# A change to a kernel

A Trainium2 kernel in raw Bass. Each change is traced through the code before it is run; then its result is given, and at the end why.

## The inputs

From the reference program:

~~~python
kernel_name = 'mk_prb_d1_jaxref_r4_6e888b'
~~~

The reference program's inputs, by name, type and shape:

~~~text
L0_attn_x: float32 [8, 1024, 256]
L0_attn_Wq: float32 [256, 256]
L0_attn_bq: float32 [256]
L0_attn_Wk: float32 [256, 256]
L0_attn_bk: float32 [256]
L0_attn_Wv: float32 [256, 256]
L0_attn_bv: float32 [256]
L0_attn_Wo: float32 [256, 256]
L0_attn_bo: float32 [256]
L0_ffn_Wg: float32 [256, 8]
L0_ffn_W1: float32 [8, 256, 352]
L0_ffn_W2: float32 [8, 256, 352]
L0_ffn_W3: float32 [8, 352, 256]
L0_ffn_Ws1: float32 [256, 704]
L0_ffn_Ws2: float32 [256, 704]
L0_ffn_Ws3: float32 [704, 256]
~~~

## The kernel

This version passes the check below. Parts that the changes do not touch are left out, as marked.

~~~python
from contextlib import ExitStack
import numpy as np
import concourse.bass as bass
from concourse import mybir
F32 = mybir.dt.float32
F32R = mybir.dt.float32r
I32 = mybir.dt.int32
ALU = mybir.AluOpType
ACT = mybir.ActivationFunctionType
AX = mybir.AxisListType
P = 128
NB, S, D = 8, 1024, 256
N = NB * S
NH, HD = 16, 16
NE, HE = 8, 352
HC = ((0, 128), (128, 128), (256, 96))
GT = 512
NG = N // GT
NT = N // P
BT = 256
NBLK = (2 * N - NE) // BT + NE
NSLOT = NBLK * BT
NCMP = N // BT
NPAIR = NB * NH // 2
NUP = 3 * NBLK
RAW = 4 * HE + 3 * D
W2_AT, W3_AT = 2 * HE, 4 * HE
PIECES = ((0, W2_AT), (W2_AT, W3_AT), (W3_AT, RAW))
SCALE = float(HD) ** -0.5
EPS = 1e-5
AHEAD = 64
FIRST = 5
# ... lines 33 to 42 stand in the diff
SCAT_AT = 26
SEMS = (
    "c_ident c_bor c_wq c_wk c_wv c_w c_ali c_one c_pad c_r x0 x1 x2 x3 xn0 xn1 xn2 qh0 qh1 ql0 ql1 vs0 vs1 op0 op1 op2 op3 md0 md1 mx0 mx1 "
    "vst asd sdw asb ox0 ox1 zero wd xg0 xg1 sc0 sc1 wb0 wb1 wb2 xs0 xs1 xs2 xs3 yr0 yr1 xr0 xr1 oro ga0 ga1 ga2 ga3 res "
    "xt qkmm vmm mxmm smm pv rtmm sct gmm up down sdn "
    "wsplh woh xh qkh vev exp acc1 rte wsh sch sg hh yev och "
    "wspll bq wol st ag ve norm xl qkl mxred m16 mtr rcp rt rtm rtd rtw rts rtp rtc wslv scl hf hl ocl s1 gf fin "
    "nhalf rstd lgc vad pad vcp ones zmem mng mnh mnl nrm wslp xb ya"
).split()
class Turn:
    def __init__(self, e, sem):
        self.e, self.sem, self.seen = e, sem, {}
    def wait_ge(self, name, value):
        if value > self.seen.get(name, 0):
            self.seen[name] = value
            self.e.wait_ge(self.sem[name], value)
class Order:
    def run(self):
# ... lines 61 to 63 left out
        for half in range(2):
            self.norm(0, half)
        self.split_weights()
        self.columns(0)
        self.stats(1, 0)
        self.stats(1, 1)
        self.split_wo()
        self.pad(0)
        self.stats(2, 0)
        for half in range(2):
            self.norm(1, half)
        self.stats(2, 1)
        n = 0
        rows0 = 0
        for g in range(NG):
            if g + 3 < NG:
                self.stats(g + 3, 0)
            if g + 2 < NG:
                self.norm(g + 2, 0)
            if 0 < g and g + 1 < NG:
                self.columns(g + 1)
# ... lines 85 to 91 stand in the diff
                    self.project_v(g, o - 4)
                if o == 4 and g == 0:
                    self.columns(1)
                if o == 1 and g + 2 < NG:
                    self.norm(g + 2, 1)
                if o == 3 and g + 3 < NG:
# ... lines 98 to 107 stand in the diff
            if rows0 == 1:
                self.place_rows(0)
            if rows0 or n >= 36:
                rows0 += 1
                if rows0 == 1:
                    self.max_rows(0)
            for r in range(4):
# ... lines 115 to 121 stand in the diff
                self.gather_weights(s // 8 - NPAIR + 5)
                self.load_slots(s // 8 - NPAIR + 5)
            if s == 8 * NPAIR - 8:
                self.load_slots(3)
            if s >= 8 * NPAIR - 8 and s % 8 in (2, 4, 6):
                self.split_block(0, s % 8 // 2 - 1)
        self.slot_columns(0)
        for s in range(8 * NPAIR, 8 * NPAIR + 2):
            n = self.attention(s, n)
        self.block_up(0, 0)
        self.split_block(1, 0)
        for b in range(NBLK):
            if b:
                self.block_up(b, 0)
            if b < NBLK - 1:
                self.slot_columns(b + 1)
            self.block_up(b, 1)
            if b == 0:
                self.heads(NPAIR - 1, 1)
# ... lines 141 to 149 left out
            if b < 2:
                self.heads(NPAIR - 1, b + 2)
# ... lines 152 to 162 left out
        for g in range(NG + 1):
            if 0 < g < NG:
# ... lines 165 to 167 left out
            if g < NG:
                self.shared_up(g, 0, 1)
                self.o_columns(g)
                self.shared_up(g, 0, 2)
            if 1 <= g < NG:
                self.load_res(g)
                for j in range(4):
                    self.gather_rows(g, j)
            if g < NG:
                if g + 1 < NG:
                    self.load_o(g + 1)
                self.shared_up(g, 1, 0)
                if g + 1 < NG:
                    self.group_columns(g + 1)
                self.shared_up(g, 1, 1)
                self.shared_up(g, 1, 2)
                if g + 2 < NG:
                    self.load_rows(g + 2)
        self.end()
# ... lines 187 to 195 stand in the diff
                elif c == "u":
                    if n < 32 * NPAIR:
# ... lines 198 to 213 stand in the diff
        if s % 2 and s // 2 < NBLK:
            self.clear_slots(s // 2, 32 * r + 4 * kc)
        g, half = divmod(r - SCAT_AT, 2)
        if 0 <= g < NG and kc % 2:
            self.scatter_rows(g, 4 * half + kc // 2, 32 * r + 4 * kc)
        if kc == 3 and half == 0 and 0 <= g + 1 < NG:
            self.load_group(g + 1)
        if r % 8 in (3, 5) and r < NPAIR - 8:
            if kc == 1:
                self.load_v(r // 8 + 1, r % 8 // 4)
            elif kc == 7:
                self.spread_v(r // 8 + 1, r % 8 // 4)
        if s % 4 == 3:
            self.route(s // 4)
        return n
    def next_pair(self, r):
        if r >= 1:
            self.heads(r - 1, 0)
# ... lines 232 to 238 stand in the diff
    def begin(self): pass
    def stats(self, g, half): pass
    def split_weights(self): pass
    def norm(self, g, half): pass
    def columns(self, g): pass
    def split_wo(self): pass
    def pad(self, i): pass
    def ones_rows(self): pass
    def project_qk(self, g, o): pass
    def project_v(self, g, j): pass
    def store_qk(self, g): pass
    def finish_v(self, g): pass
    def max_unit(self, n, bank=None): pass
    def max_rows(self, r): pass
    def place_rows(self, r): pass
    def load_v(self, b, f): pass
    def spread_v(self, b, f): pass
    def load_pair(self, r, i): pass
    def begin_heads(self): pass
    def scores(self, r, kc, hh, half): pass
    def values(self, r, kc, v): pass
# ... lines 260 to 274 left out
    def load_res(self, g): pass
    def shared_up(self, g, x, hc): pass
    def shared_down(self, g): pass
    def gather_rows(self, g, j): pass
    def o_columns(self, g): pass
    def end(self): pass
class Ring(Order):
    def __init__(self):
        self.turns = []
        self.run()
    def max_unit(self, n, bank=None):
        if bank is None:
            self.turns.append(("max", n))
    def route(self, i):
        if i == 15:
            self.turns += [("count", 0), ("count", 1)]
    def bank(self, what, i):
# ... lines 292 to 297 stand in the diff
    ctx = ExitStack()
    with ctx:
        sem = {n: ctx.enter_context(nc.semaphore("s_" + n)) for n in SEMS}
        def sbuf(stack, name, shape, dt=F32):
            return stack.enter_context(nc.sbuf_tensor(name, shape, dt))
        def dram(name, shape):
            return nc.dram_tensor(name, shape, F32).ap()
        ps = ctx.enter_context(nc.psum_tensor("ps", [P, 8, 512], F32))
        Xn = dram("Xn", [N, D])
        QKh = dram("QKh", [2 * D, N])
        QKl = dram("QKl", [2 * D, N])
        Vd = dram("Vd", [N, D])
        Alid = dram("Alid", [2, NH, 2, S])
        Oned = dram("Oned", [4, 4 * S])
        Wd = dram("Wd", [(NE + 2) * P, RAW])
        Xs = dram("Xs", [NSLOT, D])
        Ys = dram("Ys", [NSLOT, D])
        OTd = dram("OTd", [NPAIR, P, GT])
# ... lines 316 to 327 left out
        bor = sbuf(ctx, "bor", [P, D])
        Lg = sbuf(ctx, "Lg", [P, NT, NE])
        prob = sbuf(ctx, "prob", [P, 2, NT])
        slot = sbuf(ctx, "slot", [P, 2, NT], I32)
        widx = sbuf(ctx, "widx", [P, NBLK], I32)
        vst = sbuf(ctx, "vst", [P, 4, D])
        mx = sbuf(ctx, "mx", [P, 2, 2, 8, 2])
        m16 = sbuf(ctx, "m16", [P, 2, 2, 8])
        mneg = sbuf(ctx, "mneg", [P, 2, 2, 2, 8])
        mT = sbuf(ctx, "mT", [P, 2, 32])
        xr = sbuf(ctx, "xr", [P, 2, 4, D])
        OPS = sbuf(ctx, "OPS", [P, 12 * S], F32R)
        QO = OPS[:, 0:4 * S].rearrange("p (k n) -> p k n", k=4)
        KO = OPS[:, 4 * S:8 * S].rearrange("p (k n) -> p k n", k=4)
        VB = sbuf(ctx, "VB", [P, 8 * S])
        vb = VB[:, :].rearrange("p (b c n) -> p b c n", b=2, c=8)
        A = ExitStack()
# ... lines 345 to 351 stand in the diff
        xt = sbuf(A, "xt", [P, 4, 4, D])
        stats = sbuf(A, "stats", [P, 2, 4, 6])
        mv = sbuf(A, "mv", [P, 2, 4, 2])
        veps = sbuf(A, "veps", [P, 2, 4])
        rstd = sbuf(A, "rstd", [P, 2, 4])
        xn = sbuf(A, "xn", [P, 3, 4, D])
# ... lines 358 to 363 stand in the diff
        pta = sbuf(B, "pta", [P, NPT // 2, S])
        WRb = [sbuf(B, f"WR{i}", [P, RAW]) for i in range(3)]
        WB0 = sbuf(B, "WB0", [P, 2 * RAW], F32R)
        accs = sbuf(B, "accs", [P, 2, GT])
        asum = sbuf(B, "asum", [P, GT])
        sq = sbuf(B, "sq", [P, HD])
        mone = sbuf(B, "mone", [P, HD])
        sbuf(B, "spare", [P, 2 * S - 3 * GT - 2 * HD])
        ptb = sbuf(B, "ptb", [P, NPT // 2, S])
        zero = sbuf(B, "zero", [P, D])
        rt = {n: sbuf(B, "r_" + n, [P, NT, NE]) for n in ("eq", "o1", "o2", "t", "pa", "pb")}
        rt["rk"] = rt["eq"]
        rs = {n: sbuf(B, "r_" + n, [P, NT]) for n in ("m1", "m2", "r", "s")}
        cnt = {n: sbuf(B, "r_" + n, [P, NE]) for n in ("nb", "ia", "ib", "base")}
        cmpn = rt["t"][:, :, :].rearrange("p n e -> p (n e)")[:, 0:NE * NCMP].rearrange("p (e j) -> p e j", e=NE)
        cmpb = sbuf(B, "cmpb", [P, NBLK, NE])
        bex = sbuf(B, "bex", [P, NBLK])
# ... lines 381 to 388 left out
        WB = [sbuf(C, "WB0c", [P, 2 * RAW], F32R)]
# ... lines 390 to 392 left out
        CH = OPS[:, 8192:10240].rearrange("p (b c n) -> p b c n", b=2, c=2)
        CL = OPS[:, 10240:12288].rearrange("p (b c n) -> p b c n", b=2, c=2)
# ... lines 395 to 403 left out
        ring = Ring()
# ... lines 405 to 409 left out
        def over_tiles(a):
            return a.rearrange("p (u e) -> p u e", u=1).broadcast_to([P, NT, NE])
        def over_experts(a):
            return a.rearrange("p (n u) -> p n u", u=1).broadcast_to([P, NT, NE])
        def projections_over(w):
            w.wait_ge("lgc", NG)
            w.wait_ge("vmm", 4 * NG)
            w.wait_ge("wol", 1)
            for k in range(2):
                w.wait_ge(f"qh{k}", 16 * NG // 2)
                w.wait_ge(f"ql{k}", 16 * NG // 2)
                w.wait_ge(f"vs{k}", 16 * NG // 2)
            for k in range(3):
                w.wait_ge(f"xn{k}", 16 * len(range(k, NG, 3)))
        def attention_over(w):
            for k in range(2):
                w.wait_ge(f"ox{k}", 16 * NPAIR // 2)
            w.wait_ge("acc1", NPAIR)
            w.wait_ge("vcp", 2 * NB)
        class Tensor(Order):
            def __init__(self, e):
                self.e, self.w = e, Turn(e, sem)
            def mm(self, o, l, r, start, stop):
                return self.e.matmul(o, l, r, start=start, stop=stop)
            def mm3(self, o, ks, start=True, stop=True):
                n = 3 * len(ks)
                i = 0
                for lh, ll, rh, rl in ks:
                    for l, r in ((ll, rh), (lh, rl), (lh, rh)):
                        last = self.mm(o, l, r, start and i == 0, stop and i == n - 1)
                        i += 1
                return last
            def turn(self, o, in_):
# ... lines 443 to 456 stand in the diff
                if i >= 3 and o < 4:
                    self.w.wait_ge("qkh", 4 * g + o + 1)
                    self.w.wait_ge("qkl", 4 * g + o + 1)
                elif i >= 3:
                    self.w.wait_ge("vev", 4 * g + o - 3)
                return 4 + i % 3
            def project_qk(self, g, o):
                k, c0 = g % 2, (o % 2) * P
                self.w.wait_ge("xh", g + 1)
                self.w.wait_ge("xl", g + 1)
                self.w.wait_ge("wspll", 3)
                bank = self.project_bank(8 * g + o)
                self.mm3(ps[:, bank, :], [(Wqk["h"][:, o // 2, c, c0:c0 + P], Wqk["l"][:, o // 2, c, c0:c0 + P],
# ... lines 470 to 476 stand in the diff
            def ring_bank(self, what, i):
                at = ring.turns.index((what, i))
                if at >= 4:
                    was, j = ring.turns[at - 4]
                    if was == "max":
                        self.w.wait_ge("mxred", j + 1)
# ... lines 483 to 501 stand in the diff
                k, h0, n = r % 4, 64 * hh, 32 * r + 4 * kc + 2 * hh + half
                self.w.wait_ge(f"op{k}", 256 * (r // 4 + 1))
                self.w.wait_ge(f"mx{r % 2}", 32 * (r // 2 + 1))
# ... lines 505 to 510 stand in the diff
            def values(self, r, kc, v):
                b, j = divmod(r, NH // 2)
                for c in range(kc, kc + 2):
                    at = slice(max(CUTS[v] - GT * (c - kc), 0), min(CUTS[v + 1] - GT * (c - kc), GT))
                    if at.start >= at.stop:
                        continue
                    n = 16 * r + 2 * c
                    self.w.wait_ge("exp", 2 * n + 4)
# ... lines 519 to 526 stand in the diff
                            done = self.mm(ps[32 * g4:32 * g4 + 32, 3, at],
                                           vb[:, b % 2, c, 32 * (2 * j + hh):32 * (2 * j + hh) + 32],
                                           pt(n + hh)[:, half * GT:(half + 1) * GT][:, at], c == 0 and v == 0,
                                           c == 7 and v == 2)
                    if at.stop == GT:
                        done.then_inc(sem["pv"], 1)
            def route(self, i):
                if i != 15:
                    return
                flat = rt["eq"][:, :, :].rearrange("p n e -> p (n e)")
                self.w.wait_ge("rtm", 1)
                self.w.wait_ge("c_r", 32)
                self.w.wait_ge("ones", 1)
                b0 = self.ring_bank("count", 0)
                self.mm(ps[:, b0, :], tri[:, :], flat, True, True)
                b1 = self.ring_bank("count", 1)
                self.mm(ps[:, b1, :], onesm[:, :], flat, True, True).then_inc(sem["rtmm"], 1)
            def slot_columns(self, b):
                k = b % 2
                self.w.wait_ge(f"xs{b % 4}", 16 * (b // 4 + 1))
                if b < 2:
                    self.w.wait_ge("exp", 32 * NPAIR)
                self.w.wait_ge("sch", b - 1)
                self.w.wait_ge("scl", b - 1)
                for c in range(2):
                    for j in range(2):
                        q = self.turn(ps[:, k, (2 * c + j) * P:(2 * c + j + 1) * P], xslot(b)[:, j, c * P:(c + 1) * P])
                q.then_inc(sem["sct"], 1)
            def operands(self, xh, xl, wt, at, hn):
                return [(wt[:, at + c * HE:at + c * HE + hn], wt[:, RAW + at + c * HE:RAW + at + c * HE + hn],
                         xh[:, c, :], xl[:, c, :]) for c in range(2)]
            def block_up(self, b, hc):
                h0, hn = HC[hc]
                n = 3 * b + hc
                bank, wt = 2 + n % 4, WB[b % 3]
                xh, xl = CH[:, b % 2, :, 0:BT], CL[:, b % 2, :, 0:BT]
# ... lines 563 to 566 left out
                if n < 4:
                    self.w.wait_ge("exp", 32 * NPAIR)
                    self.w.wait_ge("acc1", NPAIR)
                    self.w.wait_ge("mxred", 32 * NPAIR)
                self.w.wait_ge("hf", n - 3)
                self.mm3(ps[0:hn, bank, 0:BT], self.operands(xh, xl, wt, h0, hn))
                self.mm3(ps[0:hn, bank, BT:2 * BT], self.operands(xh, xl, wt, W2_AT + h0, hn)).then_inc(sem["up"], 1)
            def block_down(self, b):
                bank, wt = 6 + b % 2, WB[b % 3]
                self.w.wait_ge("wslv", 2 * b + 2)
                if b < 2:
                    self.w.wait_ge("mxred", 32 * NPAIR)
                self.w.wait_ge("yev", b - 1)
                for j in range(2):
                    ks = []
                    for hc in range(3):
                        n, hn, a = 3 * b + hc, HC[hc][1], W3_AT + hc * D
                        self.w.wait_ge("hh", n + 1)
# ... lines 585 to 587 left out
                    q = self.mm3(ps[:, bank, j * D:(j + 1) * D], ks)
                q.then_inc(sem["down"], 1)
            def group_columns(self, g):
# ... lines 591 to 596 left out
                for c in range(2):
                    for j in range(4):
                        q = self.turn(ps[:, c, j * P:(j + 1) * P], xr[:, b % 2, j, c * P:(c + 1) * P])
                q.then_inc(sem["sct"], 1)
            def shared_up(self, g, x, hc):
# ... lines 602 to 611 left out
                self.mm3(ps[0:hn, banks[0], :], self.operands(CH[:, k, :, :], CL[:, k, :, :], wt, h0, hn)
                         ).then_inc(sem["gmm"], 1)
                self.w.wait_ge("hf", n - 1)
                self.mm3(ps[0:hn, banks[1], :], self.operands(CH[:, k, :, :], CL[:, k, :, :], wt, W2_AT + h0, hn)
                         ).then_inc(sem["up"], 1)
            def shared_down(self, g):
# ... lines 618 to 622 left out
                for j in range(4):
                    col = slice(j * P, (j + 1) * P)
                    self.mm3(ps[:, 6 + j // 2, (j % 2) * D:(j % 2) * D + D],
                             [(OH[:, c, col], OL[:, c, col], WoH[:, c, :], WoL[:, c, :]) for c in range(2)],
                             j % 2 == 0, False)
                for j in range(4):
                    col = slice(j * P, (j + 1) * P)
                    ks = []
                    for x in range(2):
                        wt = WB[(NBLK + x) % 3]
                        for hc in range(3):
                            n, hn, a = up_index(g, x, hc), HC[hc][1], W3_AT + hc * D
                            self.w.wait_ge("hh", n + 1)
# ... lines 636 to 638 left out
                    self.mm3(ps[:, 6 + j // 2, (j % 2) * D:(j % 2) * D + D], ks, False, j % 2 == 1
                             ).then_inc(sem["sdn"], 1)
        class Scalar(Order):
            def __init__(self, e):
                self.e, self.w = e, Turn(e, sem)
            def begin(self):
                e = self.e
                e.dma_start(Wst[:, 0, :, :], rows(t["Wq"])).then_inc(sem["c_wq"], 16)
                e.dma_start(Wst[:, 1, :, :], rows(t["Wk"])).then_inc(sem["c_wk"], 16)
                e.dma_start(Wvst[:, :, 0:D], rows(t["Wv"])).then_inc(sem["c_wv"], 16)
                e.dma_start(Wvst[:, :, D:D + NE], rows(t["Wg"])).then_inc(sem["c_wv"], 16)
            def split_weights(self):
                e = self.e
                self.w.wait_ge("c_wq", 16)
                e.activation(Wqk["h"][:, 0, :, :], Wst[:, 0, :, :], ACT.Copy, scale=SCALE).then_inc(sem["wsplh"], 1)
                self.w.wait_ge("c_wk", 16)
                e.copy(Wqk["h"][:, 1, :, :], Wst[:, 1, :, :]).then_inc(sem["wsplh"], 1)
                self.w.wait_ge("c_wv", 32)
                e.copy(Wv["h"][:, :, :], Wvst[:, :, :]).then_inc(sem["wsplh"], 1)
            def split_wo(self):
# ... lines 659 to 668 stand in the diff
                self.w.wait_ge("wol", 1)
                self.w.wait_ge(f"qh{k}", 16 * (g // 2))
                self.w.wait_ge(f"ql{k}", 16 * (g // 2))
                self.w.wait_ge("qkmm", 4 * g + o + 1)
# ... lines 673 to 686 stand in the diff
            def values(self, r, kc, v):
                if kc == 6 and v == 2:
                    projections_over(self.w)
                    self.w.wait_ge(f"ox{r % 2}", 16 * (r // 2))
                    self.w.wait_ge("pv", 8 * (r + 1))
                    self.e.copy(accs[:, r % 2, :], ps[:, 3, :]).then_inc(sem["acc1"], 1)
            def route(self, i):
                if i == 11:
                    self.w.wait_ge("rtd", 1)
                    self.e.activation(rs["s"][:, :], rs["s"][:, :], ACT.Exp).then_inc(sem["rte"], 1)
            def split_block(self, b, i):
                if b > NBLK + 1:
                    return
                lo, hi = PIECES[i]
                self.w.wait_ge(f"wb{b % 3}", 16 * (b // 3 + 1))
                self.w.wait_ge("down", b - 2)
                if b in (1, 2):
                    self.w.wait_ge("acc1", NPAIR)
                    self.w.wait_ge("zero", 16 * NBLK)
                    self.w.wait_ge("wd", 80 * (NE + 2))
                self.e.copy(WB[b % 3][:, lo:hi], WR[b % 3][:, lo:hi]).then_inc(sem["wsh"], 1)
            def slot_columns(self, b):
# ... lines 709 to 711 left out
                self.e.copy(CH[:, k, :, 0:BT], ps[:, k, :].rearrange("p (c n) -> p c n", c=2)).then_inc(sem["sch"], 1)
            def block_up(self, b, hc):
                hn, n = HC[hc][1], 3 * b + hc
                s, k, bank = n % 8, n % 4, 2 + n % 4
                self.w.wait_ge("hf", n - 3)
                self.w.wait_ge("up", n + 1)
                self.e.activation(sgq[0:hn, k, :], ps[0:hn, bank, 0:BT], ACT.Silu).then_inc(sem["sg"], 1)
# ... lines 719 to 722 left out
                self.e.copy(HH[0:hn, s, 0:BT], hfq[0:hn, k, :]).then_inc(sem["hh"], 1)
            def block_down(self, b):
                k, bank = b % 2, 6 + b % 2
                self.w.wait_ge(f"yr{k}", 16 * (b // 2))
                self.w.wait_ge("down", b + 1)
                self.e.copy(yr[:, k, 0:2, :].rearrange("p j d -> p (j d)"), ps[:, bank, :]).then_inc(sem["yev"], 1)
            def group_columns(self, g):
# ... lines 730 to 732 left out
                self.e.copy(CH[:, b % 2, :, :], ps[:, 0:2, :]).then_inc(sem["sch"], 1)
            def o_columns(self, g):
                self.w.wait_ge("sdn", 4 * g)
                self.w.wait_ge("oro", 32 * (g + 1))
                self.e.copy(OH[:, :, :], orow[:, :, :]).then_inc(sem["och"], 1)
            def shared_up(self, g, x, hc):
# ... lines 739 to 742 left out
                self.e.activation(sg[0:hn, k, :], ps[0:hn, 2 + 2 * (n % 2), :], ACT.Silu).then_inc(sem["sg"], 1)
# ... lines 744 to 748 left out
                self.e.copy(HH[0:hn, s, :], hf[0:hn, k, :]).then_inc(sem["hh"], 1)
        class Vector(Order):
# ... lines 751 to 753 left out
            def stats(self, g, half):
                e, k = self.e, g % 2
                self.w.wait_ge(f"x{g % 4}", 16 * (g // 4 + 1))
                for j in (2 * half, 2 * half + 1):
                    q = e.bn_stats(stats[:, k, j, :], xt[:, g % 4, j, :])
                q.then_inc(sem["st"], 1)
                if half:
# ... lines 761 to 766 left out
            def split_weights(self):
# ... lines 768 to 773 left out
                                ALU.subtract).then_inc(sem["wspll"], 1)
                self.w.wait_ge("wsplh", 3)
                e.tensor_tensor(Wv["l"][:, :, :], Wvst[:, :, :], Wv["h"][:, :, :].bitcast(F32),
                                ALU.subtract).then_inc(sem["wspll"], 1)
            def split_wo(self):
                e = self.e
                self.w.wait_ge("c_w", 64)
                e.tensor_scalar(bqk[:, 0:2], bqk[:, 0:2], SCALE, None, ALU.mult).then_inc(sem["bq"], 1)
                self.w.wait_ge("woh", 1)
                e.tensor_tensor(WoL[:, :, :], Wost, WoH[:, :, :].bitcast(F32), ALU.subtract).then_inc(sem["wol"], 1)
            def norm(self, g, half):
                k, n = g % 2, g % 3
                self.w.wait_ge("rstd", g + 1)
                self.w.wait_ge("xt", g - 2)
                self.w.wait_ge(f"xn{n}", 16 * (g // 3))
                for j in (2 * half, 2 * half + 1):
                    q = self.e.tensor_scalar(xn[:, n, j, :], xt[:, g % 4, j, :], mv[:, k, j, 0:1],
# ... lines 791 to 800 stand in the diff
                self.w.wait_ge("bq", 1)
                self.w.wait_ge(f"ql{k}", 16 * (g // 2))
                self.w.wait_ge("qkh", 4 * g + o + 1)
                self.e.scalar_tensor_tensor(qkL[:, k, o, :], ps[:, bank, :], bqk[:, o:o + 1],
# ... lines 805 to 814 stand in the diff
                    self.w.wait_ge("mxmm", n + 1)
                    self.e.reduce_max(mx[:, r % 2, hh, i, :], ps[:, bank - 1:bank + 1, :], AX.X).then_inc(sem["mxred"], 2)
                if u == 31:
                    self.w.wait_ge("mxred", n + 1)
                    self.w.wait_ge("mnl", r - 1)
                    self.e.tensor_reduce(m16[:, r % 2, :, :], mx[:, r % 2, :, :, :], AX.X, ALU.max).then_inc(sem["m16"], 1)
            def max_rows(self, r):
                self.w.wait_ge("mnl", r + 1)
                self.w.wait_ge(f"md{r % 2}", 16 * (r // 2))
                self.e.transpose(mT[:, r % 2, :], mneg[:, r % 2, :, :, :].rearrange("p h l i -> p (h l i)")
                                 ).then_inc(sem["mtr"], 1)
            def route(self, i):
                next(self.routing, None)
            def chain(self, q):
                q.then_inc(sem["rt"], 1)
                self.done = self.w.seen.get("rt", 0) + 1
                self.w.wait_ge("rt", self.done)
# ... lines 832 to 842 left out
            def route_tokens(self):
                e, w, chain = self.e, self.w, self.chain
                projections_over(w)
# ... lines 846 to 864 left out
                b0 = ps[:, ring.bank("count", 0), :].rearrange("p (n e) -> p n e", e=NE)
                b1 = ps[:, ring.bank("count", 1), :].rearrange("p (n e) -> p n e", e=NE)
# ... lines 867 to 881 left out
                chain(e.tensor_tensor(cmpn[:, :, :], total.rearrange("p (e u) -> p e u", u=1).broadcast_to([P, NE, NCMP]),
                                      crow[:, 8:8 + NCMP].rearrange("p (u j) -> p u j", u=1).broadcast_to([P, NE, NCMP]),
# ... lines 884 to 891 left out
                while sh < NE:
                    chain(e.tensor_copy(ib[:, 0:sh], ia[:, 0:sh]))
                    yield
                    chain(e.tensor_tensor(ib[:, sh:NE], ia[:, sh:NE], ia[:, 0:NE - sh], ALU.add))
# ... lines 896 to 900 left out
                chain(e.tensor_tensor(
                    cmpb[:, :, :],
                    crow[:, 8 + NCMP:8 + NCMP + NBLK].rearrange("p (b u) -> p b u", u=1).broadcast_to([P, NBLK, NE]),
                    ia[:, :].rearrange("p (u e) -> p u e", u=1).broadcast_to([P, NBLK, NE]), ALU.is_ge))
# ... lines 905 to 907 left out
                chain(e.tensor_scalar(bex[:, :], bex[:, :], float(NE - 1), float(P), ALU.min, ALU.mult))
# ... lines 909 to 933 left out
            def slot_columns(self, b):
# ... lines 935 to 937 left out
                self.e.tensor_tensor(CL[:, k, :, 0:BT], ps[:, k, :].rearrange("p (c n) -> p c n", c=2),
                                     CH[:, k, :, 0:BT].bitcast(F32), ALU.subtract).then_inc(sem["scl"], 1)
            def block_up(self, b, hc):
                e = self.e
                hn, n = HC[hc][1], 3 * b + hc
                s, k, bank = n % 8, n % 4, 2 + n % 4
                self.w.wait_ge("hh", n - 3)
                self.w.wait_ge("hl", n - 3)
                self.w.wait_ge("sg", n + 1)
                e.tensor_tensor(hfq[0:hn, k, :], ps[0:hn, bank, BT:2 * BT], sgq[0:hn, k, :], ALU.mult
# ... lines 948 to 950 left out
                self.w.wait_ge("hh", n + 1)
                e.tensor_tensor(HL[0:hn, s, 0:BT], hfq[0:hn, k, :], HH[0:hn, s, 0:BT].bitcast(F32),
                                ALU.subtract).then_inc(sem["hl"], 1)
            def group_columns(self, g):
# ... lines 955 to 957 left out
                self.e.tensor_tensor(CL[:, b % 2, :, :], ps[:, 0:2, :], CH[:, b % 2, :, :].bitcast(F32),
# ... lines 959 to 964 left out
            def shared_up(self, g, x, hc):
# ... lines 966 to 968 left out
                self.w.wait_ge("hh", max(n - 1, NUP))
# ... lines 970 to 972 left out
                e.tensor_tensor(hf[0:hn, k, :], ps[0:hn, 3 + 2 * (n % 2), :], sg[0:hn, k, :], ALU.mult
                                ).then_inc(sem["hf"], 1)
                self.w.wait_ge("hh", n + 1)
                e.tensor_tensor(HL[0:hn, s, :], hf[0:hn, k, :], HH[0:hn, s, :].bitcast(F32),
                                ALU.subtract).then_inc(sem["hl"], 1)
            def shared_down(self, g):
# ... lines 979 to 981 left out
                for j in range(4):
# ... lines 983 to 985 left out
                    e.scalar_tensor_tensor(yr[:, k, j, :], gath[:, j, 0, :], prob[:, 0, i:i + 1],
                                           ps[:, 6 + j // 2, (j % 2) * D:(j % 2) * D + D], ALU.mult, ALU.add
# ... lines 988 to 991 left out
                if g == NG - 1:
# ... lines 993 to 1001 left out
        class Pool(Order):
# ... lines 1003 to 1015 left out
            def stats(self, g, half):
                if half:
# ... lines 1018 to 1021 left out
            def pad(self, i):
                if i >= NPAD:
                    return
                self.w.wait_ge("rstd", min(i + 2, NG))
                self.e.memset(vb.rearrange("p b c (h d) -> p (b c) h d", d=32)[:, 2 * i:2 * i + 2, :, HD:32], 1.0
                              ).then_inc(sem["pad"], 1)
            def finish_v(self, g):
                e, k = self.e, g % 2
                self.w.wait_ge("vad", g)
                self.w.wait_ge("vev", 4 * g + 4)
                e.tensor_copy(Lg[:, 4 * g:4 * g + 4, :], vs[:, k, :, D:D + NE]).then_inc(sem["lgc"], 1)
                self.w.wait_ge("c_w", 64)
                e.tensor_tensor(vs[:, k, :, 0:D], vs[:, k, :, 0:D],
                                bvr[:, :].rearrange("p (u d) -> p u d", u=1).broadcast_to([P, 4, D]), ALU.add
                                ).then_inc(sem["vad"], 1)
# ... lines 1037 to 1048 left out
            def begin_heads(self):
                e = self.e
                projections_over(self.w)
                e.dma_start(tri[:, :], t["c_tri"]).then_inc(sem["c_r"], 16)
                e.dma_start(crow[:, :], t["c_row"]).then_inc(sem["c_r"], 16)
                e.memset(onesm[:, :], 1.0).then_inc(sem["ones"], 1)
                e.memset(mone[:, :], -1.0).then_inc(sem["ones"], 1)
                e.memset(zero[:, :], 0.0).then_inc(sem["zmem"], 1)
            def max_unit(self, n, bank=None):
                e = self.e
                r, u = divmod(n, 32)
                k2 = r % 2
                if u == 31:
                    self.w.wait_ge("m16", r + 1)
                    e.tensor_scalar(m16[:, k2, :, :], m16[:, k2, :, :], -1.0, None, ALU.mult).then_inc(sem["mng"], 1)
                    self.w.wait_ge("mtr", r - 1)
                    self.w.wait_ge("mng", r + 1)
                    e.tensor_copy(mneg[:, k2, :, 0, :].bitcast(F32R), m16[:, k2, :, :]).then_inc(sem["mnh"], 1)
                    self.w.wait_ge("mnh", r + 1)
                    e.tensor_tensor(mneg[:, k2, :, 1, :], m16[:, k2, :, :], mneg[:, k2, :, 0, :], ALU.subtract
                                    ).then_inc(sem["mnl"], 1)
# ... lines 1070 to 1079 left out
            def pack_expert(self, x):
                e = self.e
                if x < NE:
                    w1, w2, w3 = t["W1"][x], t["W2"][x], t["W3"][x]
                else:
                    a = (x - NE) * HE
# ... lines 1086 to 1105 left out
            def scatter_rows(self, g, i, n):
# ... lines 1107 to 1111 left out
                j, c = divmod(i, 2)
# ... lines 1113 to 1115 left out
            def gather_weights(self, b):
                k = b % 3
                if b < NBLK:
                    self.w.wait_ge("rtw", 1)
                    self.w.wait_ge("wd", 80 * (NE + 2))
# ... lines 1121 to 1125 left out
                else:
                    e0 = (NE + b - NBLK) * P
# ... lines 1128 to 1153 left out
            def shared_down(self, g):
# ... lines 1155 to 1160 left out
                if g < NG - 1:
# ... lines 1162 to 1164 left out
        class Sync(Order):
# ... lines 1166 to 1170 left out
            def begin(self):
# ... lines 1172 to 1180 left out
                e.dma_start(bvr[:, :], t["bv"].rearrange("(a n) -> a n", a=1).broadcast_to([P, D])
# ... lines 1182 to 1186 left out
            def norm(self, g, half):
                if half:
                    self.w.wait_ge("norm", 2 * g + 2)
                    self.e.dma_start(xn_v[g], xn[:, g % 3, :, :]).then_inc(sem[f"xn{g % 3}"], 16)
                    if g + 4 < NG:
                        self.load_x(g + 4)
            def store_qk(self, g):
                k = g % 2
                at = slice(g * GT, (g + 1) * GT)
                self.w.wait_ge("qkh", 4 * g + 4)
                self.e.dma_start(QKh.rearrange("(o p) n -> p o n", p=P)[:, :, at], qkH[:, k, :, :].bitcast(F32)
                                 ).then_inc(sem[f"qh{k}"], 16)
                self.w.wait_ge("qkl", 4 * g + 4)
                self.e.dma_start(QKl.rearrange("(o p) n -> p o n", p=P)[:, :, at], qkL[:, k, :, :].bitcast(F32)
                                 ).then_inc(sem[f"ql{k}"], 16)
            def finish_v(self, g):
                k = g % 2
                self.w.wait_ge("vad", g + 1)
                self.e.dma_start(v_v[g], vs[:, k, :, 0:D]).then_inc(sem[f"vs{k}"], 16)
            def load_pair(self, r, i):
                b, j = divmod(r, NH // 2)
                k = r % 4
                at = slice(b * S, (b + 1) * S)
# ... lines 1210 to 1214 left out
                for f in range(2):
                    self.w.wait_ge(f"qh{f}", 16 * (b + 1))
                    self.w.wait_ge(f"ql{f}", 16 * (b + 1))
# ... lines 1218 to 1232 left out
            def place_rows(self, r):
                self.w.wait_ge(f"md{r % 2}", 16 * (r // 2 + 1))
                for hh in range(2):
                    self.e.dma_start(QO[64 * hh + 52:64 * hh + 54, r % 4, :].bitcast(F32),
                                     Md[r % 2, 16 * P * hh:16 * P * (hh + 1)].rearrange("(l n) -> l n", l=2)
                                     ).then_inc(sem[f"mx{r % 2}"], 16)
            def heads(self, r, i):
# ... lines 1240 to 1245 left out
                elif i == 1:
# ... lines 1247 to 1249 left out
                elif i == 2:
# ... lines 1251 to 1257 left out
            def load_slots(self, b):
                self.w.wait_ge("zero", 16 * NBLK)
                for k in range(2):
                    self.w.wait_ge(f"sc{k}", 64 * NG)
# ... lines 1262 to 1277 left out
            def load_res(self, g):
                self.w.wait_ge("acc1", NPAIR)
                self.w.wait_ge("ya", g)
                self.e.dma_start(xres, x_v[g]).then_inc(sem["res"], 16)
            def shared_down(self, g):
                k = g % 2
                if g < NG - 1:
# ... lines 1285 to 1290 left out
            def end(self):
                self.w.wait_ge("yr0", 16 * ((NBLK + 1) // 2 + NG // 2))
                self.w.wait_ge("yr1", 16 * (NBLK // 2 + NG // 2 + 3))
# ... lines 1294 to 1309 left out
def constants():
    slopes = (1.0 / 2.0 ** (np.arange(NH, dtype=np.float32) / NH)).astype(np.float32)
    k = np.arange(S, dtype=np.float32) - (S - 1)
# ... lines 1313 to 1319 left out
    return {"c_ident": np.eye(P, dtype=np.float32), "c_one": np.ones((4, 4 * S), np.float32), "c_alibi": alibi, "c_tri": tri, "c_row": row}
_NAMES = {"L0_attn_x": "x", "L0_attn_Wq": "Wq", "L0_attn_bq": "bq", "L0_attn_Wk": "Wk", "L0_attn_bk": "bk",
          "L0_attn_Wv": "Wv", "L0_attn_bv": "bv", "L0_attn_Wo": "Wo", "L0_attn_bo": "bo", "L0_ffn_Wg": "Wg",
          "L0_ffn_W1": "W1", "L0_ffn_W2": "W2", "L0_ffn_W3": "W3", "L0_ffn_Ws1": "Ws1", "L0_ffn_Ws2": "Ws2",
          "L0_ffn_Ws3": "Ws3"}
def kernel(**inputs):
# ... lines 1326 to 1334 left out
    out = nc.dram_tensor("out_0", (NB, S, D), F32, kind="ExternalOutput").ap()
# ... lines 1336 to 1338 left out
~~~

## The check

Each version is built for the chip and then run in the instruction-level simulator with its race detector on. The run must end, and the outputs must be finite and agree with the reference within bounds. A version can fail by a data race, a semaphore race, a deadlock, NaN or inf, wrong values, a read of memory that it has not written, or a refusal by the build. The simulator fills memory that was never written with NaN and refuses most reads of bytes that still belong to an earlier tile. The race detector takes semaphore waits and drains, with what follows from them, as order. Queue order serves between TensorE's matmuls and transposes, except in the row-tile case below; on another engine it does not order a compute instruction's write after an earlier compute instruction's read, whatever the distance. It also counts as data races, when nothing orders them, two engines on one PSUM bank and 32-partition quadrant, reads included; two matmuls from different row tiles of one tiling mode into one bank and quadrant; and two Pool instructions in which different Q7 cores both read or both write the same 16 partitions, the cores being counted from each operand's start partition. A wait on an engine's compute instruction covers its earlier compute instructions. Most reads of SBUF or PSUM bytes last written under another tensor's name are refused, padding included.

## Change 1, to the kernel above

~~~diff
--- before.py
+++ after.py
@@ -33,10 +33,12 @@
 PAIR_AT = (2, 6, 11, 13)
 V_AT = 10
 NPAD = 8
-UNITS = (0, 2, 5, 7)
+UNITS = (1, 5)
+MAX_BANKS = (2, 3, 7)
 CUTS = (0, 352, 672, 2 * 512)
 ORDER = "SuSuSuPSuSuSuPSuSuP"
-ORDER0 = "SuuSuuSuuPSuSuuSuPSuuSuP"
+RAMP = ("SuSuuSuPSuSuSuPSuuSuP", "SuSuuSuPSuSuSuPSuSuP", "SuSuuSuPSuSuSuPSuSuP", "SuSuuSuPSuSuSuPSuSuP")
+FIRST_STEP = "LSuuSuLSuSuLSuSuLSuSuuP"
 DOUBLE = (2, 6, 10, 14)
 KMAX, KEXP = 52, 54
 NPT = 8
@@ -85,7 +87,7 @@
             self.pad(g + 1)
             if g == 0:
                 self.ones_rows()
-            for o in range(8):
+            for o in range(8 if g < NG - 1 else 4):
                 if o < 4:
                     self.project_qk(g, o)
                 else:
@@ -98,10 +100,12 @@
                     self.stats(g + 3, 1)
                 if o == 3:
                     self.store_qk(g)
-                if g >= FIRST and o in UNITS and n < AHEAD:
-                    self.max_unit(n, 7)
-                    n += 1
-            self.finish_v(g)
+                if g >= FIRST and (o in UNITS or g == NG - 1 and o == 3):
+                    for i in range(2):
+                        self.max_unit(n, MAX_BANKS[n % 3])
+                        n += 1
+            if g < NG - 1:
+                self.finish_v(g)
             if 0 <= g - V_AT < 2:
                 self.load_v(0, g - V_AT)
                 self.spread_v(0, g - V_AT)
@@ -115,7 +119,6 @@
                 if 0 <= g - PAIR_AT[r] < 2:
                     for i in range(2):
                         self.load_pair(r, 2 * (g - PAIR_AT[r]) + i)
-        self.begin_heads()
         for s in range(8 * NPAIR):
             n = self.attention(s, n)
             if s % 8 == 0 and NPAIR - 5 <= s // 8 < NPAIR - 2:
@@ -187,9 +190,12 @@
     def attention(self, s, n):
         r, kc = divmod(s, 8)
         if s % 2 == 0:
-            i = v = 0
-            for c in ORDER if r else ORDER0:
-                if c == "S":
+            i = v = last = 0
+            for c in FIRST_STEP if s == 0 else RAMP[kc // 2] if r < 4 else ORDER:
+                if c == "L":
+                    self.project_v(NG - 1, last)
+                    last += 1
+                elif c == "S":
                     if r < NPAIR:
                         self.scores(r, kc + i // 4, i // 2 % 2, i % 2)
                     i += 1
@@ -198,16 +204,19 @@
                         self.max_unit(n)
                         n += 1
                 else:
-                    if v == 1 and kc == (0 if r else 4) and r + 1 < NPAIR:
+                    if v == (1 if r else 2) and kc == (4 if r < 4 else 0) and r + 1 < NPAIR:
                         self.max_rows(r + 1)
                     if s >= 2:
                         self.values(*divmod(s - 2, 8), v)
                     v += 1
+            if s == 0:
+                self.finish_v(NG - 1)
+                self.begin_heads()
             if kc == 0:
                 self.next_pair(r)
-            elif kc == 6 and r == 0:
-                self.place_rows(1)
-            elif kc >= 4 and r >= 1:
+            elif kc == 6 and r < 4:
+                self.place_rows(r + 1)
+            if kc >= 4 and r >= 1:
                 self.heads(r - 1, kc // 2 - 1)
         if r % 2 == 0 and r // 2 < NE + 2 and kc == 1:
             self.pack_expert(r // 2)
@@ -232,7 +241,7 @@
         for i in range(4):
             if 1 <= r and r + 3 < NPAIR:
                 self.load_pair(r + 3, i)
-            if i == 1 and 1 <= r and r + 1 < NPAIR:
+            if i == 1 and 4 <= r and r + 1 < NPAIR:
                 self.place_rows(r + 1)
         if r >= 2:
             self.heads(r - 2, 3)
@@ -292,6 +301,11 @@
         return 4 + self.turns.index((what, i)) % 4
 def rows(w):
     return w.rearrange("(c p) n -> p c n", p=P)
+def unit(n):
+    r, u = divmod(n, 32)
+    if r < 2:
+        return r, 1 - u % 2, u // 4, u // 2 % 2
+    return r, 1 - u // 2 % 2, u // 4, u % 2
 def up_index(g, x, hc):
     return NUP + 6 * g + 3 * x + hc
 def build(nc, t, out):
@@ -345,7 +359,6 @@
         Wst = sbuf(A, "Wst", [P, 2, 2, D])
         Wqk = {k: sbuf(A, "W" + k, [P, 2, 2, D], F32R) for k in ("h", "l")}
         Wvst = sbuf(A, "Wvst", [P, 2, D + NE])
-        Wv = {k: sbuf(A, "Wv" + k, [P, 2, D + NE], F32R) for k in ("h", "l")}
         bqk = sbuf(A, "bqk", [P, 4])
         bvr = sbuf(A, "bvr", [P, D])
         nhalf = sbuf(A, "nhalf", [P, 4])
@@ -358,6 +371,7 @@
         XH, XL = (sbuf(A, n, [P, 2, 2, GT], F32R) for n in ("XH", "XL"))
         qkH, qkL = (sbuf(A, n, [P, 2, 4, GT], F32R) for n in ("qkH", "qkL"))
         vs = sbuf(A, "vs", [P, 2, 4, D + NE])
+        Wv = {k: sbuf(A, "Wv" + k, [P, 2, D + NE], F32R) for k in ("h", "l")}
         Wost = vs[:, 1, 0:2, 0:D]
         A.close()
         B = ExitStack()
@@ -443,14 +457,13 @@
                 return self.e.transpose(o, in_, ident[:, :])
             def columns(self, g):
                 w = self.w
-                b = 2 * (g % 2)
                 w.wait_ge("c_ident", 16)
                 w.wait_ge("norm", 2 * g + 2)
-                w.wait_ge("xh", g - 1)
-                w.wait_ge("xl", g - 1)
+                w.wait_ge("xh", g)
+                w.wait_ge("xl", g)
                 for c in range(2):
                     for j in range(4):
-                        last = self.turn(ps[:, b + c, j * P:(j + 1) * P], xn[:, g % 3, j, c * P:(c + 1) * P])
+                        last = self.turn(ps[:, c, j * P:(j + 1) * P], xn[:, g % 3, j, c * P:(c + 1) * P])
                 last.then_inc(sem["xt"], 1)
             def project_bank(self, i):
                 g, o = divmod(i - 3, 8)
@@ -470,7 +483,12 @@
                                            XH[:, k, c, :], XL[:, k, c, :]) for c in range(2)]).then_inc(sem["qkmm"], 1)
             def project_v(self, g, j):
                 k = g % 2
-                bank = self.project_bank(8 * g + 4 + j)
+                if g < NG - 1:
+                    bank = self.project_bank(8 * g + 4 + j)
+                else:
+                    bank = 3
+                    self.w.wait_ge("mxred", ring.turns[0][1])
+                    self.w.wait_ge("vev", 4 * g + j)
                 self.mm3(ps[:, bank, 0:D + NE], [(XH[:, k, c, j * P:(j + 1) * P], XL[:, k, c, j * P:(j + 1) * P],
                                                   Wv["h"][:, c, :], Wv["l"][:, c, :])
                                                  for c in range(2)]).then_inc(sem["vmm"], 1)
@@ -483,19 +501,20 @@
                     else:
                         self.w.wait_ge("rtc", j + 1)
                 else:
-                    self.w.wait_ge("vev", 4 * NG)
+                    self.w.wait_ge("qkh", 4 * NG)
+                    self.w.wait_ge("qkl", 4 * NG)
+                    self.w.wait_ge("vev", 4 * (NG - 1))
                     if at == 3:
                         self.w.wait_ge("mxred", ring.turns[0][1])
                 return 4 + at % 4
             def max_unit(self, n, bank=None):
-                r, u = divmod(n, 32)
-                hh, i, half = 1 - u // 2 % 2, u // 4, u % 2
+                r, hh, i, half = unit(n)
                 k, h0 = r % 4, 64 * hh
                 self.w.wait_ge(f"op{k}", 256 * (r // 4 + 1))
                 if bank is None:
                     bank = self.ring_bank("max", n)
                 else:
-                    self.w.wait_ge("mxred", n)
+                    self.w.wait_ge("mxred", n - 2)
                 self.mm(ps[:, bank, :], QO[h0:h0 + KMAX, k, i * P:(i + 1) * P],
                         KO[h0:h0 + KMAX, k, half * GT:(half + 1) * GT], True, True).then_inc(sem["mxmm"], 1)
             def scores(self, r, kc, hh, half):
@@ -505,6 +524,7 @@
                 if n < 3:
                     self.w.wait_ge("xh", NG)
                     self.w.wait_ge("xl", NG)
+                    self.w.wait_ge("mxred", ring.turns[0][1])
                 self.w.wait_ge("exp", n - 2)
                 self.mm(ps[:, n % 3, :], KO[h0:h0 + KEXP, k, kc * P:(kc + 1) * P],
                         QO[h0:h0 + KEXP, k, half * GT:(half + 1) * GT], True, True).then_inc(sem["smm"], 1)
@@ -519,8 +539,7 @@
                     self.w.wait_ge("vcp", 2 * b + 2)
                     if c == 0:
                         self.w.wait_ge("acc1", r)
-                        self.w.wait_ge("xh", NG)
-                        self.w.wait_ge("xl", NG)
+                        self.w.wait_ge("vev", 4 * NG)
                     for hh in range(2):
                         for half in range(2):
                             g4 = 2 * hh + half
@@ -659,10 +678,9 @@
                 self.w.wait_ge("c_w", 64)
                 self.e.copy(WoH[:, :, :], Wost).then_inc(sem["woh"], 1)
             def columns(self, g):
-                b = 2 * (g % 2)
                 self.w.wait_ge("vmm", 4 * (g - 1))
                 self.w.wait_ge("xt", g + 1)
-                self.e.copy(XH[:, g % 2, :, :], ps[:, b:b + 2, :]).then_inc(sem["xh"], 1)
+                self.e.copy(XH[:, g % 2, :, :], ps[:, 0:2, :]).then_inc(sem["xh"], 1)
             def project_qk(self, g, o):
                 k, bank = g % 2, 4 + (8 * g + o) % 3
                 self.w.wait_ge("bq", 1)
@@ -673,14 +691,16 @@
                 self.e.activation(qkH[:, k, o, :], ps[:, bank, :], ACT.Identity,
                                   bias=bqk[:, o:o + 1]).then_inc(sem["qkh"], 1)
             def project_v(self, g, j):
-                k, bank = g % 2, 4 + (8 * g + 4 + j) % 3
+                k, bank = g % 2, 4 + (8 * g + 4 + j) % 3 if g < NG - 1 else 3
                 self.w.wait_ge(f"vs{k}", 16 * (g // 2))
                 self.w.wait_ge("vmm", 4 * g + j + 1)
                 self.e.copy(vs[:, k, j, :], ps[:, bank, 0:D + NE]).then_inc(sem["vev"], 1)
             def scores(self, r, kc, hh, half):
                 m, n = 16 * r + 2 * kc + hh, 32 * r + 4 * kc + 2 * hh + half
                 if m % NPT >= NPT // 2:
-                    projections_over(self.w)
+                    for k in range(2):
+                        self.w.wait_ge(f"qh{k}", 16 * NG // 2)
+                        self.w.wait_ge(f"ql{k}", 16 * NG // 2)
                 self.w.wait_ge("pv", m // 2 - 3)
                 self.w.wait_ge("smm", n + 1)
                 self.e.activation(pt(m)[:, half * GT:(half + 1) * GT], ps[:, n % 3, :], ACT.Exp).then_inc(sem["exp"], 1)
@@ -791,10 +811,10 @@
                                              rstd[:, k, j:j + 1], ALU.subtract, ALU.mult)
                 q.then_inc(sem["norm"], 1)
             def columns(self, g):
-                k, b = g % 2, 2 * (g % 2)
+                k = g % 2
                 self.w.wait_ge("vmm", 4 * (g - 1))
                 self.w.wait_ge("xh", g + 1)
-                self.e.tensor_tensor(XL[:, k, :, :], ps[:, b:b + 2, :], XH[:, k, :, :].bitcast(F32),
+                self.e.tensor_tensor(XL[:, k, :, :], ps[:, 0:2, :], XH[:, k, :, :].bitcast(F32),
                                      ALU.subtract).then_inc(sem["xl"], 1)
             def project_qk(self, g, o):
                 k, bank = g % 2, 4 + (8 * g + o) % 3
@@ -805,10 +825,10 @@
                                             qkH[:, k, o, :].bitcast(F32), ALU.add, ALU.subtract
                                             ).then_inc(sem["qkl"], 1)
             def max_unit(self, n, bank=None):
-                r, u = divmod(n, 32)
-                hh, i, half = 1 - u // 2 % 2, u // 4, u % 2
+                u = n % 32
+                r, hh, i, half = unit(n)
                 bank = ring.bank("max", n) if bank is None else bank
-                if u // 2 not in DOUBLE or r < 3:
+                if u // 2 not in DOUBLE or n < 192:
                     self.w.wait_ge("mxmm", n + 1)
                     self.e.reduce_max(mx[:, r % 2, hh, i, half:half + 1], ps[:, bank, :], AX.X).then_inc(sem["mxred"], 1)
                 elif half:
~~~

### Trace

**1. Hunks in order.**
- Constants: `UNITS = (1, 5)`, `MAX_BANKS = (2, 3, 7)`, `RAMP`, `FIRST_STEP`.
- `run`: group 15 projects only o = 0..3; max units come in pairs over banks 2, 3, 7; `finish_v(15)` and `begin_heads` leave the loop.
- `attention`: `L` issues `project_v(15, j)`; `max_rows`/`place_rows` move for r < 4; `finish_v(15)` and `begin_heads` follow s = 0; `heads` becomes a plain `if`.
- `next_pair`: `place_rows` only from r = 4.
- `unit(n)`: new (hh, i, half) order for r < 2.
- `Wv` moves to the end of stack A.
- Tensor: `columns` always on banks 0-1; the last `project_v` on bank 3; new waits in `ring_bank`, `max_unit`, `scores`, `values`.
- Scalar and Vector: the same banks; `scores` waits only on `qh`/`ql`; the double reduce starts at n = 192.

**2. Units before attention.** g = 5..14 give 4 each (40); g = 15 gives o = 1 and o = 3 (4). So `ring.turns[0][1]` = 44. `rows0` starts at `n >= 36`, after g = 13; unit 31 is issued at g = 12, so `max_rows(0)` finds `mnl` 1. `place_rows(0)` follows at g = 14. Units 32-35 (g = 13) need pair 1, loaded at g = 6 and 7.

**3. Does each unit precede its `max_rows`?** `FIRST_STEP` has 10 `u` (n = 54); r = 0 adds 7+7+7, passing 68 at kc = 4 and ending at 75. The first three `RAMP` strings have 8, 7, 7, the fourth 7, so 29 per pair: r = 1 starts at 75, r = 2 at 104, r = 3 at 133, r = 4 at 162.
- `max_rows(1)`: kc = 4, v = 2, n = 68 ≥ 64.
- `max_rows(2)`: kc = 4, v = 1: 75+8+7 = 90, plus 4 before the first P and 3 before the second = 97 ≥ 96.
- `max_rows(3)`: 104+22 = 126, but 128 is needed.

**4. Recount against the passing constant.** `ORDER = "SuSuSuPSuSuSuPSuSuP"` holds 3+3+2 = 8 `u`, which is 32 per pair, as steady state requires. Step 3 undercounted. `"SuSuuSuPSuSuSuPSuuSuP"` is 4+3+3 = 10; `"SuSuuSuPSuSuSuPSuSuP"` is 4+3+2 = 9. `FIRST_STEP` is 3+2+2+3 = 10. Hence r = 0 ends at 44+10+27 = 81, and r = 1, 2, 3 add 37 each: 118, 155, 192.
- `max_rows(1)`: 54+9+9 = 72 ≥ 64.
- `max_rows(2)`: 81+19+7 = 107 ≥ 96; `max_rows(3)`: 144 ≥ 128; `max_rows(4)`: 181 ≥ 160.
- r = 4, kc = 0, v = 1: 192+6 ≥ 192 for `max_rows(5)`.
- Pair r+3 is loaded in `next_pair(r)` at kc = 0; units of pair 4 (n = 128) start during r = 2.

No wait precedes its producer.

**5. Double reduce.** `ps[:, bank - 1:bank + 1, :]` needs the odd unit on bank 5 or 7. `at` = n − 44 is even for even n; `route(15)` falls at s = 63, n a multiple of 32, and adds two turns. Parity holds. The even unit's reuse wait `mxred` j+1 is met by the `+2` of unit j+1, issued earlier than j+4.

**6. Banks 0-1 in `columns`.** Tensor `columns(g)` waits `xh`, `xl` ≥ g: both reads for g−1 are done. Vector waits `xh` g+1 before reading, so ScalarE and VectorE do not meet on the bank. The last call, `columns(15)`, is covered by `xh`/`xl` NG in `scores` n < 3.

**7. Banks 2, 3, 7.** Unit n waits `mxred` n−2: the reduce of unit n−3, same bank, is done. For r < 2, `hh = 1 - u % 2` alternates row tiles h0 = 64, 0; neighbours sit on different banks, and same-bank units are ordered through `mxred`. All 32 (hh, i, half) appear, identically on Tensor and Vector. Score n = 2 on bank 2 and `project_v(15, 0)` on bank 3 wait `mxred` 44. `vev` 60+j orders each `L` after the copy before it; `values` c = 0 waits `vev` 64. Ring banks 4-6 wait `qkh`, `qkl` 64 and `vev` 60.

**8. SBUF under `pta`.** ScalarE's exp for m < 4 writes `pta` (16384 B) with no projection wait, for m < 3 now before `vmm` 64. A's first bytes: `Wst` 4096, `Wqk` 8192 (to 12288), `Wvst` 2112 (to 14400), `bqk` 16, `bvr` 1024 (about 14416-15440), `nhalf` 16, then `xt`. `Wv` has moved out, which protects the `L` matmuls. `bvr` was at about 18640 before; it now lies inside `pta`, in its last row (12288-16384). Both stacks open after `VB`; line 363 opens B and `pta` is the next line.

**9. Who reads `bvr` last?** Pool `finish_v(15)`: `e.tensor_tensor(vs[:, k, :, 0:D], vs[:, k, :, 0:D], bvr...)`, after `vev` ≥ 64. It is now issued after step s = 0. Step s = 0 issues scores i = 0..7: m = 0,0,1,1,2,2,3,3. The definition of `pt` is left out; the test `m % NPT >= NPT // 2` for the `ptb` half puts m = 3 in `pta[:, 3, :]`, bytes 12288-14336 for half 0 and 14336-16384 for half 1. The exp of n = 7 therefore overwrites `bvr`.

**10. Is that write ordered after Pool's read?** For m = 3, Scalar waits only `pv` ≥ −2 and `smm` ≥ 8. `projections_over` on ScalarE first comes in `values` at kc = 6. Tensor score n = 7 waits `op0`, `mx0`, `exp` 5; `mx0` and `op0` come from Sync DMAs issued before `finish_v(15)`. Nothing leads to `vad` 16. In the other direction, Pool waits `vev` 64, incremented by the fourth `L` copy, which stands before scores i = 6, 7 in `"LSuSuuP"`; so Pool's read is not after the exp either. Exp n = 7 (ScalarE write) and the bias add (Pool read) are unordered on the same bytes. In the passing version `bvr` lay beyond `pta`, so the early exps missed it.

**11. The rest of `pta`.** `Wqk` reads finish before `qkmm` 64, which ScalarE waited for; `Wst`, `Wvst` were read before `wspll` 3, waited by Tensor. `bqk` is read by Vector up to `qkl` 64; Tensor waits `qkl` 64 at ring unit 44, before score n = 1, so `smm` 8 covers it. `xt` reads are covered by `norm` 32 in `columns(15)`.

**12. `ptb` with reduced waits.** B: `pta` 16384, `WRb` 26112, `WB0` 17408, then 8192: `ptb` spans 68096-84480. A: `xt` from about 15460, `xn` ends near 44500, `XH`/`XL` near 60900, `qkH` to 77300, `qkL` to 93700. `ptb` lies on `qkH`/`qkL`, whose store DMAs `qh`/`ql` 128 cover. `begin_heads` keeps `projections_over` on Pool, after `finish_v(15)`, whose `vs1` store Sync issues first: no cycle.

**13. Weighing.** The PSUM banks, counts and `ptb` close. The exp of n = 7 against Pool's read of `bvr` has no order on any schedule. If the exp lands first, the read could be refused as bytes written under `pta`; but Pool starts right after `vev` 64, two exps ahead, so an unordered write after the read is the likelier report. The forecast is a data race in step s = 0.

Verdict before the run: it fails with a data race (chance of passing: 10 in 100).

### Result

The version failed with a data race.

~~~text
RaceCondition: Single-core race (core 0)
WRITE(pta) without proper synchronization with prior op READ(bvr) which is Pool instruction #75, but this WRITE is only synchronized with Pool instructions through #73.
Prior Instruction I-36374 :  PL TensorTensor out=[dt.float32@vs_set+1056:[[2112, 128], [264, 4], [1, 256]]] in=[dt.float32@vs_set+1056:[[2112, 128], [264, 4], [1, 256]], dt.float32@bvr_set:[[256, 128], [0, 4], [1, 256]]] op=AluOpType.add  update:S[s_vad]++1
Current Instruction I-29594 : ACT Activation wait:S[s_smm]>=8 out=[dt.float32@pta_set+3584:[[4096, 128], [1, 512]]] in=[dt.float32@ps_set+512:[[4096, 128], [1, 512]], 0, 1, 0] func=ActivationFunctionType.Exp  update:S[s_exp]++1
~~~

## Trying a fix

Steps 8 to 10 found it. `bvr_set` is Pool #75's bias add; `pta_set+3584` with `s_smm>=8` is exp n = 7. The `Wv` move dragged `bvr` under `pta`; moving `bvr` to the end of A avoids delaying early exps on `vad`.

~~~diff
--- before.py
+++ after.py
@@ -361,5 +361,4 @@
         Wvst = sbuf(A, "Wvst", [P, 2, D + NE])
         bqk = sbuf(A, "bqk", [P, 4])
-        bvr = sbuf(A, "bvr", [P, D])
         nhalf = sbuf(A, "nhalf", [P, 4])
         xt = sbuf(A, "xt", [P, 4, 4, D])
@@ -373,4 +372,5 @@
         vs = sbuf(A, "vs", [P, 2, 4, D + NE])
         Wv = {k: sbuf(A, "Wv" + k, [P, 2, D + NE], F32R) for k in ("h", "l")}
+        bvr = sbuf(A, "bvr", [P, D])
         Wost = vs[:, 1, 0:2, 0:D]
         A.close()
~~~

A keeps its total; `bvr` lands near 105250-106280, bytes that `vs` held in the passing version. Writers that wait `vs1` 128 there follow `vad` 16. Everything from `nhalf` to `Wv` slides down 1024 bytes: `xt` enters `pta` further, still covered by `norm` 32, and `ptb` still lies on `qkH` and `qkL`. The left-out tail of B and a second fault hidden by this one are the remaining risks; a pass is likelier. Chance of passing: 80 in 100.

The patched version passed the check.

The run confirms that moving `bvr` lifts the reported race and that no other fault shows; it was not run on a chip. The patch cures the fault, adds no wait and gives up no part of the change. The left-out tail of B, which the forecast called a risk, gave no report; who writes it stays unread. A ScalarE wait on `vad` 16 before the exp of n = 7 was another place, untried.

## Why change 1 failed

The rule comes from the check: a write must be ordered after an earlier read on another engine by semaphore waits or drains, or by what follows from them.

Before the change, the early exps had no projection wait either. `bvr` was protected by its place, about byte 18640, past the 16384 bytes of `pta`, and `finish_v(NG - 1)` was issued before attention began.

A chip would be harmed whenever the exp lands first, since group 15's V would get exp values as bias (not run). The Trainium skill, "Trainium Architecture — The Big Picture", calls unsynchronised access to the same memory a real hazard.

The trace in hindsight. Steps 8 to 10 decided it, and they hold.

Step 3 is false: "r = 0 adds 7+7+7" is 9+9+9; "8, 7, 7, the fourth 7, so 29 per pair" is 10, 9, 9, 9, so 37; the 97 for `max_rows(2)` is 107, and "104+22 = 126" is 144. Step 4 corrected these. Step 1 is false in one place: before the change `begin_heads` stood after the group loop, so only `finish_v(15)` left it.

Step 9 inferred the left-out `pt`; the message's offset confirms it. Step 13's doubt is settled: the message reports the write after the read. Step 11 skipped `nhalf`, also inside `pta`, whose readers are left out; the patched version keeps it there and passed.

To carry over. When a change adds, resizes, removes or moves an allocation in a closed stack whose bytes a later stack reuses, or moves a last read of such a tensor later, recompute every offset after the edit. For each tensor under a buffer of the later stack, find the waits or drains, or what follows from them, that order its last read before the writes to those bytes.
